# A change to a kernel

A Trainium2 kernel in Tile. Each change is traced through the code before it is run; then its result is given, and at the end why.

## The inputs

From the reference program:

~~~python
kernel_name = 'mk_adj_resnorm_d2_adj_64_8d294f'
def setup_inputs(seed: int = 0):
    np.random.seed(seed)
    _w = jnp.asarray
    def _rec_inputs():
        import jax
        import jax.numpy as jnp
        _gk = jax.random.key(seed)
        x = -0.006082 + 1.001 * jax.random.normal(jax.random.fold_in(_gk, 1), (128, 128, 64), jnp.float32)
        _a = jax.random.bernoulli(jax.random.fold_in(_gk, 2), 0.03125, (128, 128, 128))
        _a = jnp.logical_or(_a, jnp.swapaxes(_a, -1, -2))
        _a = jnp.logical_or(_a, jnp.eye(128, dtype=bool))
        _af = _a.astype(jnp.float32)
        _af = _af * jax.random.uniform(jax.random.fold_in(_gk, 3), (128, 128, 128), jnp.float32, 0.05, 4.42607)
        adj = _af
        return x, adj
    x, adj = _rec_inputs()
    def _L0_gnn_setup():
        import jax, jax.numpy as jnp
        import numpy as np
        key = jax.random.key(seed)
        ks = jax.random.split(key, 6)
        B, N, F, H, O = (2, 512, 64, 192, 64)
        x = jax.random.normal(ks[0], (B, N, F), dtype=jnp.float32)
        adj = jax.random.normal(ks[1], (B, N, N), dtype=jnp.float32)
        W1 = jax.random.normal(ks[2], (2 * F, H), dtype=jnp.float32) * (1.0 / np.sqrt(2 * F))
        b1 = jax.random.normal(ks[3], (H,), dtype=jnp.float32) * 0.02
        W2 = jax.random.normal(ks[4], (H, O), dtype=jnp.float32) * (1.0 / np.sqrt(H))
        b2 = jax.random.normal(ks[5], (O,), dtype=jnp.float32) * 0.02
        return {'x': x, 'adj': adj, 'W1': W1, 'b1': b1, 'W2': W2, 'b2': b2}
    _L0_gnn_all = _L0_gnn_setup()
    _L0_gnn_in = {k: v for k, v in _L0_gnn_all.items() if k in ('W1', 'b1', 'W2', 'b2', )}
    del _L0_gnn_all
    def _L1_gnn_setup():
        import jax, jax.numpy as jnp
        import numpy as np
        key = jax.random.key(seed)
        ks = jax.random.split(key, 8)
        B, N, D, H, O = (4, 4096, 64, 128, 64)
        feat = jax.random.normal(ks[0], (B, N, D), dtype=jnp.float32)
        adj = jax.random.uniform(ks[1], (B, N, N), dtype=jnp.float32)
        def lin(k, fan_in, fan_out):
            k1, k2 = jax.random.split(k)
            bound = 1.0 / np.sqrt(fan_in)
            W = jax.random.uniform(k1, (fan_in, fan_out), minval=-bound, maxval=bound, dtype=jnp.float32)
            b = jax.random.uniform(k2, (fan_out,), minval=-bound, maxval=bound, dtype=jnp.float32)
            return (W, b)
        W1, b1 = lin(ks[2], D, H)
        W2, b2 = lin(ks[3], H, H)
        W3, b3 = lin(ks[4], H, O)
        return {'feat': feat, 'adj': adj, 'W1': W1, 'b1': b1, 'W2': W2, 'b2': b2, 'W3': W3, 'b3': b3}
    _L1_gnn_all = _L1_gnn_setup()
    _L1_gnn_in = {k: v for k, v in _L1_gnn_all.items() if k in ('W1', 'b1', 'W2', 'b2', 'W3', 'b3', )}
    del _L1_gnn_all
    return {
        "x": x,
        "adj": adj,
        "L0_gnn_W1": _L0_gnn_in["W1"],
        "L0_gnn_b1": _L0_gnn_in["b1"],
        "L0_gnn_W2": _L0_gnn_in["W2"],
        "L0_gnn_b2": _L0_gnn_in["b2"],
        "L1_gnn_W1": _L1_gnn_in["W1"],
        "L1_gnn_b1": _L1_gnn_in["b1"],
        "L1_gnn_W2": _L1_gnn_in["W2"],
        "L1_gnn_b2": _L1_gnn_in["b2"],
        "L1_gnn_W3": _L1_gnn_in["W3"],
        "L1_gnn_b3": _L1_gnn_in["b3"],
    }
~~~

## The kernel

This version passes the check below. Parts that the changes do not touch are left out, as marked.

~~~python
from contextlib import ExitStack
import concourse.bass as bass
import concourse.tile as tile
from concourse import mybir
from concourse.masks import make_identity
from concourse._compat import with_exitstack
F32 = mybir.dt.float32
BF16 = mybir.dt.bfloat16
I32 = mybir.dt.int32
AF = mybir.ActivationFunctionType
OP = mybir.AluOpType
AX = mybir.AxisListType
# ... lines 13 to 17 left out
def gnn_kernel(ctx: ExitStack, tc: tile.TileContext, x, adj, w1, b1, w2, b2,
               v1, c1, v2, c2, v3, c3, out):
    nc = tc.nc
    B, N, F = x.shape
    H = w1.shape[1]
    O = w2.shape[1]
    H1 = v1.shape[1]
    P = 128
    HB = H // 3
    assert N == P and 2 * F == P and 2 * HB == P and H == 3 * HB and H1 == P and O == F and B % 4 == 0
    NP = B // 2
    LAY, E = [], 0
# ... lines 30 to 37 left out
    def const(shape, dt, name):
        return cpool.tile(shape, dt, name=name)
    degs = const([P, B], F32, "degs")
    with ExitStack() as fast:
        loads = fast.enter_context(tc.tile_pool(name="loads", bufs=8))
        prep = fast.enter_context(tc.tile_pool(name="prep", bufs=5))
        work = fast.enter_context(tc.tile_pool(name="work", bufs=5))
        ps_e = fast.enter_context(tc.tile_pool(name="ps_e", bufs=1, space=bass.MemoryType.PSUM))
        ps_m = fast.enter_context(tc.tile_pool(name="ps_m", bufs=1, space=bass.MemoryType.PSUM))
# ... lines 47 to 49 left out
class Flow:
# ... lines 51 to 60 left out
        self.mode = ""
# ... lines 62 to 76 left out
    def give(self, bank, event):
        self.free.append((event[0], bank))
    def _ready(self, step):
        engine, cost, after, banks, fn = step
        t = 0.0
        for ev in after:
# ... lines 83 to 95 left out
    def _switch(self, engine, mode):
        return self.CHANGE.get((self.mode, self._kind(mode)), 0.0) if engine == "PE" else 0.0
    def _rank(self, th):
        return th[0], th[1]
    def run(self):
        while self.threads:
# ... lines 102 to 105 left out
            else:
                t, th = min(ready, key=lambda r: (r[0], *self._rank(r[1])))
                first = th[4][0].split()[0].partition(":")[0]
                near = t + (self.NEAR_PE if first == "PE" else self.NEAR)
# ... lines 110 to 114 left out
            if banks:
                if not self.under_way:
                    self.free.sort(key=lambda f: f[0])
                args = [self.free.pop(0)[1] for _ in range(banks)]
            for e in engine.split():
                e, _, mode = e.partition(":")
                self.clock[e] = t + cost
                if e == "PE":
                    self.mode = self._kind(mode)
            fn(*args)
            self._next(th, ([t + cost + self.LAG], *args))
def sparse(tc, env):
    g = type("env", (), dict(env))
    nc, P, N, F, H, O, HB, H1, NP, E = (
# ... lines 129 to 137 stand in the diff
    AHEAD = 4
    DUE = {
        "prepare": (-43.06, -42.93, -39.21, -39.08, -35.87),
        "sort_x": (-26.76, -10.46, -10.33, -3.14, -3.02, 2.5, 2.63, 2.76, 2.89),
        "sort_mask": (-26.12, -25.99, -25.86, -23.42, -23.29, -23.16, -13.67, -13.28, -13.03,
                      -12.77, -2.63, -2.25, -1.99, -1.73),
        "turn": (-36.9, -36.77),
        "project_c": (-32.15, -29.32, -29.2, -29.07, -28.94, -4.17, -4.04),
        "finish": (12.64, 19.44, 19.57, 21.62, 21.75, 21.88, 22.01, 28.04, 28.17, 29.2, 33.56,
                   33.69, 33.82, 34.71, 43.31, 43.44, 44.47, 44.6, 46.52, 46.65, 48.06, 48.19,
                   59.87),
        "unit": [(-1.48, 0.96, 1.09), (2.12, 2.25, 2.37), (3.02, 3.14, 3.27), (3.66, 3.79, 3.91),
                 (4.68, 4.81, 4.94), (5.07, 5.2, 5.33), (5.97, 6.1, 6.22), (6.35, 6.48, 6.61),
                 (7.25, 11.61, 11.74)],
# ... lines 152 to 155 left out
    def begin_thread(name, p, gen):
        flow.start(ROUND * p, DUE[name], gen)
    def event(*key):
        return EV.setdefault(key, [])
    def happened(ev, *key):
        event(*key)[:] = ev
# ... lines 162 to 169 left out
    HALVES = (slice(0, P // 2), slice(P // 2, P))
    def tiled(out, lhsT, rhs, **kw):
        for h in HALVES:
            nc.tensor.matmul(out[h], lhsT[:, h], rhs, **kw)
    def upper(t):
        return t.bitcast(BF16).rearrange("p (n two) -> p n two", two=2)[:, :, 1]
    def flat(t):
        return t.rearrange("p s n -> p (s n)")
    const, temp = g.const, g.const
    SP = [0.7]
    def queued(cost):
        SP[0] = max(SP[0], max(flow.clock.values(), default=0.0)) + cost
        return [SP[0] + 2.6]
    def fetch(t, src):
        nc.sync.dma_start(t, src)
    ident = const([P, P], F32, "ident")
    identb = const([P, P], BF16, "identb")
    onesb = const([P, 2 * P], BF16, "onesb")
    mhalf = const([P, 2], F32, "mhalf")
    mone = const([P, 1], F32, "mone")
    small = const([P, P], BF16, "small")
    mtwo = const([P, HB], BF16, "mtwo")
    iotb = const([P, P], BF16, "iotb")
    iotf = const([P, P], F32, "iotf")
    prefix = const([P, P], BF16, "prefix")
    tie = const([P, P], BF16, "tie")
    jcol = const([P, 2], F32, "jcol")
    slotc = const([P, E], BF16, "slotc")
    srow = const([P, 3, P], F32, "srow")
    srow2 = const([P, P], BF16, "srow2")
    w1s = temp([P, 2, H], F32, "w1s")
    w2s = temp([P, 3, O], F32, "w2s")
# ... lines 202 to 209 stand in the diff
    v3s = const([P, O], F32, "v3s")
    b2r = const([P, O], F32, "b2r")
    b2p = const([P, O], BF16, "b2p")
    NR = 2 * O
    rows = temp([P, NR], F32, "rows")
    rowp = const([P, NR], BF16, "rowp")
    c3p = rowp
    cc = const([P, 6], F32, "cc")
    mean = temp([P, 2], F32, "mean")
    scratch = [temp([P, NR], BF16, "hi"), flat(work.tile([P, 3, N], F32, name="hm", bufs=4)), temp([P, NR], BF16, "mid"),
               temp([P, NR], BF16, "low")]
    first = const([P, NB], F32, "first")
    hit = const([P, NB], F32, "hit")
    bad = const([P, 1], BF16, "bad")
# ... lines 224 to 230 stand in the diff
    def op(engine, cost, fn, name, *after):
        ev, = yield (engine, cost, made(*after), 0, fn)
        happened(ev, "const", name)
    def halves(queue, t, src, ap):
        for s in range(2):
            queue.dma_start(t[s * F:(s + 1) * F],
                            bass.AP(tensor=src.tensor, offset=src.offset, ap=ap))
    def arrive():
        def fetch_w():
            halves(nc.scalar, w1s, g.w1, [[H, F], [F * H, 2], [1, H]])
            halves(nc.scalar, w2s, g.w2, [[O, HB], [HB * O, 3], [1, O]])
            nc.scalar.activation(mean[:, 0:1], mone, AF.Exp)
        yield from op("ACT", 4.1, fetch_w, "w2")
# ... lines 244 to 249 stand in the diff
        happened(queued(0.5), "const", "b2")
    def arrive_late():
        fetch(v2s, g.v2)
        fetch(v3s, g.v3)
        for s in range(2):
            fetch(v1d[s * F:(s + 1) * F], g.v1)
        for k, c in enumerate((g.c1, g.c2)):
            fetch(cc[:, 2 + k:3 + k], c.rearrange("(h one) -> h one", one=1))
        fetch(rows.rearrange("p (t n) -> p t n", t=2),
              bass.AP(tensor=g.c3.tensor, offset=g.c3.offset, ap=[[0, P], [0, 2], [1, O]]))
        happened(queued(2.2), "const", "v")
        happened([queued(1.6)[0] + 3.0], "const", "c")
    def parts(row, to, n):
        hi, rest, mid, low = (t[:, :n] for t in scratch)
        return [("hi", lambda e: e.tensor_copy(hi, row)),
                ("rest", lambda e: e.tensor_sub(rest, row, hi)),
                ("mid", lambda e: e.tensor_copy(mid, rest)),
                ("low", lambda e: e.tensor_sub(low, rest, mid))] + [
                    (f"{i}", lambda e, i=i, t=t: e.tensor_copy(to[32 * i:32 * i + 1, :],
                                                               t[32 * i:32 * i + 1, :]))
                    for i, t in enumerate((hi, mid, low))]
    def consts_pool():
# ... lines 272 to 283 left out
        flow.start(0.1, [0.0], consts_prefix(below))
        flow.start(DUE["sort_x"][0], [0.0], consts_slots())
    def consts_slots():
        v = nc.gpsimd
        iota = dict(allow_small_or_imprecise_dtypes=True)
        for i, (base, n, p0, p1, s) in enumerate(LAY):
# ... lines 290 to 296 left out
        yield from op("POOL", 0.2, lambda: v.memset(b2p, 0.0), "b2p0")
        for s in range(2):
            yield from op("POOL", 0.3, lambda: v.memset(v1p[:, s], 0.0), f"v1p0{s}")
    def consts_prefix(below):
        v = nc.vector
        below, pre0 = below[:, :N], below[:, N:]
        yield from op("DVE", 0.2, lambda: v.tensor_scalar(pre0, below, 0.0, None, op0=OP.is_ge),
                      "pre0", "below")
        yield from op("DVE", 0.2, lambda: v.scalar_tensor_tensor(
            prefix, below, 0.0, pre0, op0=OP.is_gt, op1=OP.add), "prefix", "pre0")
    def consts_dve():
        v = nc.vector
        yield from op("DVE", 0.2, lambda: v.memset(small, 1.0 / P), "small")
        yield from op("DVE", 0.3, lambda: v.memset(onesb, 1.0), "onesb")
        yield from op("DVE", 0.2, lambda: v.tensor_copy(identb, ident), "identb", "ident")
        yield from op("DVE", 0.15, lambda: v.tensor_scalar(jcol, jcol, 1.0 / P, None, op0=OP.mult),
# ... lines 313 to 319 stand in the diff
        yield from op("DVE", 0.1, lambda: v.memset(mtwo, -2.0), "mtwo")
        def scale():
            for p0, p1, s in BLOCKS:
# ... lines 323 to 329 stand in the diff
        yield from op("DVE", 0.25, lambda: v.tensor_scalar(wc[:, 0:H], w1s[:, 1], -1.0, None,
                                                           op0=OP.mult), "wc0", "w1")
        def transpose(t):
            for c in range(3):
                nc.tensor.transpose(t[:HB, c * P:(c + 1) * P], wc[:, c * HB:(c + 1) * HB], ident)
        ev, t = yield ("PE", 0.9, made("wc0", "ident"), 1, transpose)
        ev, = yield ("DVE", 0.5, [ev], 0, lambda: v.tensor_copy(
            wt.rearrange("h c k -> h (c k)"), t[:HB, :3 * P]))
        flow.give(t, ev)
        def product(t):
            for c in range(3):
                nc.tensor.matmul(t[:, :O], wt[:, c, :], w2s[:HB, c, :],
                                 start=(c == 0), stop=(c == 2))
        ev, t = yield ("PE", 1.0, [ev] + made("w2"), 1, product)
        ev, = yield ("DVE", 0.2, [ev], 0, lambda: v.tensor_scalar(wc[:, H:H + O], t[:, :O], 0.5,
                                                                  None, op0=OP.mult))
# ... lines 346 to 358 stand in the diff
            yield from op("POOL", 0.25, lambda: fn(nc.gpsimd), "b2" + name, *last)
            last = ["b2" + name]
        happened(event("const", "b22"), "const", "b2p")
    def consts_banks():
        def fill():
            for t in edges:
                for k in range(2):
                    nc.tensor.matmul(t[:, 2 * k * P:2 * (k + 1) * P], identb, onesb,
                                     start=(k == 0), stop=(k == 1))
        yield from op("PE", 1.7, fill, "banks", "identb", "onesb")
    def consts_late():
        v = nc.vector
# ... lines 371 to 377 stand in the diff
                nc.scalar.copy(v1p[s * F:(s + 1) * F, s, :], v1d[s * F:(s + 1) * F])
        yield from op("ACT", 0.6, v1diag, "v1p", "v", "v1p01")
        onesf = temp([P, P], F32, "onesf")
        yield from op("DVE", 0.2, lambda: v.memset(onesf, 1.0), "onesf")
        def sums(t):
            nc.tensor.matmul(t[:, O:O + 1], v2s, onesf[:, 0:1], start=True, stop=True)
            nc.tensor.matmul(t[:, :O], onesf, v3s, start=True, stop=True)
        ev, t = yield ("PE", 0.6, made("onesf", "v", "c"), 1, sums)
        c3 = rows[:, :O]
        ev, = yield ("DVE", 0.2, [ev], 0, lambda: v.tensor_sub(cc[:, 3:4], cc[:, 3:4], t[:, O:O + 1]))
        ev, = yield ("DVE", 0.2, [ev], 0, lambda: v.tensor_scalar(cc[:, 0:2], cc[:, 2:4], -1.0, None, op0=OP.mult))
        ev, = yield ("DVE", 0.2, [ev], 0, lambda: v.tensor_copy(cc[:, 4:6], cc[:, 2:4]))
        ev, = yield ("DVE", 0.2, [ev], 0, lambda: v.tensor_scalar(cc[:, 2:4], cc[:, 2:4], 1.0, None, op0=OP.add))
        happened(ev, "const", "cc")
        ev, = yield ("DVE", 0.2, [ev], 0, lambda: v.tensor_sub(c3, c3, t[:, :O]))
        flow.give(t, ev)
        for k, w in enumerate((v3s, c3)):
            m = mean[:, k:k + 1]
            for fn in (lambda: v.tensor_reduce(m, w, AX.X, OP.add),
                       lambda: v.tensor_scalar(m, m, 1.0 / O, None, op0=OP.mult),
                       lambda: v.tensor_scalar(w, w, m, None, op0=OP.subtract)):
                ev, = yield ("DVE", 0.2, [ev], 0, fn)
        ev, = yield ("DVE", 0.2, [ev], 0, lambda: v.tensor_copy(rows[:, O:], c3))
        happened(ev, "const", "v3s")
        happened(ev, "const", "rows")
        last = ["rows", "rowp0", "b2p"]
# ... lines 404 to 406 left out
        happened(event("const", "row2"), "const", "rowp")
    def load(p):
        ADJ[p] = loads.tile([P, 2, N], F32, name="adj")
        nc.sync.dma_start(ADJ[p], g.adj[2 * p:2 * p + 2].rearrange("b j k -> j b k"))
        XX[p] = loads.tile([P, 2, F], F32, name="xx", bufs=14)
        nc.sync.dma_start(XX[p], g.x[2 * p:2 * p + 2].rearrange("b j f -> j b f"))
    def prepare(p):
# ... lines 414 to 421 left out
        ev, = yield ("DVE", 0.54, [event("load", p)], 0, count)
# ... lines 423 to 427 left out
        ev, = yield ("POOL PORT", 0.32, [ev] + made("jcol"), 0, keys)
        def spread(key):
            for s in range(2):
                tiled(key[:, s * N:(s + 1) * N], degb[:, s:s + 1].to_broadcast([P, P]),
                      identb, start=True, stop=True)
        ev, key = yield ("PE:t", 0.12, [ev] + made("identb"), 1, spread)
# ... lines 434 to 440 left out
        ev, = yield ("DVE", 0.54, [ev] + made("tie"), 0, rank)
        flow.give(key, ev)
# ... lines 443 to 445 left out
                nc.vector.tensor_scalar(perm[:, s, :], iotf, pos[:, s:s + 1], None, op0=OP.is_equal)
        ev, = yield ("DVE PORT", 0.3, [ev] + made("iotf"), 0, permute)
        begin_thread("sort_x", p, sort_x(p, ev))
        begin_thread("sort_mask", p, sort_mask(p, ev))
    def sort_x(p, ev):
        d, xx, perm = S[p], XX[p], S[p]["perm"]
        def sort(xps):
            for s in range(2):
                nc.tensor.matmul(xps[s * F:(s + 1) * F, :N], xx[:, s, :], perm[:, s, :],
                                 start=True, stop=True)
        ev, xps = yield ("PE:t", 0.28, [ev], 1, sort)
        xsT = prep.tile([P, N], F32, name="xsT")
        ev, = yield ("ACT", act(N), [ev], 0, lambda: nc.scalar.copy(xsT, xps[:, :N]))
        flow.give(xps, ev)
# ... lines 460 to 495 stand in the diff
        ev, = yield ("POOL PORT", 1.05, [ev, evs], 0, lambda: nc.gpsimd.tensor_sub(corr, ea, sa))
        happened(ev, "corr", p)
    def sort_mask(p, ev):
        d, a, perm = S[p], ADJ[p], S[p]["perm"]
        def sort(t):
            for s in range(2):
                tiled(t[:, s * N:(s + 1) * N], d["mk"][:, s, :], upper(perm[:, s, :]),
                      start=True, stop=True)
            for s in range(2):
                tiled(t[:, (2 + s) * N:(3 + s) * N], upper(perm[:, s, :]), identb,
                      start=True, stop=True)
        ev, t = yield ("PE:t", 0.22, [ev], 1, sort)
        mtp = d["mtp"] = prep.tile([P, 2, N], BF16, name="mtp", bufs=7)
        permT = d["permT"] = prep.tile([P, 2, N], F32, name="permT", bufs=7)
        evm, = yield ("ACT", act(2 * N), [ev], 0, lambda: nc.scalar.copy(flat(mtp), t[:, :2 * N]))
        happened(evm, "mtp", p)
        ev, = yield ("ACT", act(2 * N), [ev], 0, lambda: nc.scalar.copy(flat(permT), t[:, 2 * N:]))
        flow.give(t, ev)
        happened(ev, "permT", p)
        ev, vps = yield ("PE:t", 0.12, [evm] + made("prefix"), 1,
                         lambda vps: tiled(vps[:, :2 * N], prefix, flat(mtp),
                                           start=True, stop=True))
        vp = prep.tile([P, 2, N], BF16, name="vp")
        ev, = yield ("ACT", act(2 * N), [ev], 0, lambda: nc.scalar.copy(flat(vp), vps[:, :2 * N]))
        flow.give(vps, ev)
        oh = d["oh"] = prep.tile([P, 2 * E], BF16, name="oh", bufs=5)
        for i, (base, n, p0, p1, sl) in enumerate(LAY):
            w = p1 - p0
            c = slice(base, base + n)
            ev, = yield ("DVE PORT", 0.08 + n / 960, [ev] + made("slotc"), 0,
                         lambda: nc.vector.tensor_tensor(
                             oh[:, 2 * base:2 * (base + n)].rearrange("p (b s w) -> p b s w", b=2, w=w),
                             vp[:, :, p0:p1].rearrange("p b (o w) -> p b o w", o=1)
                             .to_broadcast([P, 2, sl, w]),
                             slotc[:, c].rearrange("p (b s w) -> p b s w", b=1, w=w)
                             .to_broadcast([P, 2, sl, w]),
                             op=OP.is_equal))
            happened(ev, "oh", p, i)
    def turn(p):
        d, a, xx = S[p], ADJ[p], XX[p]
        def transpose(t):
            for s in range(2):
                nc.tensor.transpose(t[:, s * N:(s + 1) * N], a[:, s, :], ident)
            nc.tensor.transpose(t[:, 2 * N:3 * N], flat(xx), ident)
        ev, t = yield ("PE:x", 0.33, [event("load", p)] + made("ident"), 1, transpose)
        turned = d["turned"] = prep.tile([P, 3, N], F32, name="turned", bufs=9)
        ev, = yield ("ACT", act(3 * N), [ev], 0,
                     lambda: nc.scalar.copy(flat(turned), t[:, :3 * N]))
        flow.give(t, ev)
        happened(ev, "turned", p)
        begin_thread("project_c", p, project_c(p, ev))
    def project_c(p, ev):
        d = S[p]
        cols = H + O
        def project(*cps):
            for s in range(2):
                k = slice(s * F, (s + 1) * F)
# ... lines 553 to 561 stand in the diff
        d["cp"] = lambda i, s, c: low[:, s, c] if i == 2 else upper((cf, rest)[i][:, s, :])[:, c]
        hi = []
        for s in range(2):
            e, = yield ("ACT", act(cols), [ev], 0,
                        lambda: nc.scalar.copy(cf[:, s, :], cps[s][:, :cols]))
            hi.append(e)
        for s in range(2):
            ev, = yield ("DVE", dve(cols), [hi[s]], 0,
                         lambda: nc.vector.tensor_sub(rest[:, s, :], cps[s][:, :cols],
                                                      upper(cf[:, s, :])))
            flow.give(cps[s], ev)
        ev, = yield ("POOL PORT", 1.12, [ev], 0,
                     lambda: nc.gpsimd.tensor_sub(flat(low), flat(rest), upper(flat(rest))))
        happened(ev, "cp", p)
    LATE = NP - 1
    def norm(p, yps, ev, name, rest, shift):
        y = work.tile([P, 2, O], F32, name="y", bufs=6)
        ev, = yield ("DVE", dve(2 * O), [ev], 0,
                     lambda: nc.vector.tensor_add(flat(y), yps[:, :2 * O], flat(rest)))
        flow.give(yps, ev)
        st = work.tile([P, 2, 3], F32, name="st", bufs=12)
        ev, = yield ("DVE", 0.2, [ev], 0,
                     lambda: nc.vector.bn_stats(st.rearrange("p s t -> p (s t)"),
                                                y.rearrange("p s f -> p f s")))
        ve = work.tile([P, 2], F32, name="ve", bufs=12)
        rs = work.tile([P, 2], F32, name="rs", bufs=12)
        o = work.tile([P, 2, F], F32, name=name, bufs=6)
        def variance(v):
            v.tensor_scalar(ve, st[:, :, 2], 1.0 / F, EPS, op0=OP.mult, op1=OP.add)
        def power():
            nc.gpsimd.tensor_tensor(rs, ve, mhalf, op=OP.pow)
        def both(t):
            return t.rearrange("p (s o) -> p s o", o=1).to_broadcast([P, 2, F])
        def scale():
            t = y
            if shift:
                nc.gpsimd.tensor_sub(o, y, st[:, :, 1:2].to_broadcast([P, 2, F]))
                t = o
            nc.gpsimd.tensor_tensor(o, t, both(rs), op=OP.mult)
        def apply(v, s):
            if shift:
                v.tensor_scalar(o[:, s, :], y[:, s, :], st[:, s, 1:2], rs[:, s:s + 1],
                                op0=OP.subtract, op1=OP.mult)
            else:
                v.tensor_scalar(o[:, s, :], y[:, s, :], rs[:, s:s + 1], None, op0=OP.mult)
        if p < LATE:
            ev, = yield ("POOL", 1.1, [ev] + made("mhalf"), 0,
# ... lines 609 to 611 left out
        ev, = yield ("DVE", 0.1, [ev], 0, lambda: variance(nc.vector))
        ev, = yield ("POOL", 0.7, [ev] + made("mhalf"), 0, power)
        if shift:
            ev, = yield ("DVE", 0.4, [ev], 0, lambda: [apply(nc.vector, s) for s in range(2)])
        else:
            have = ev
            ev, = yield ("ACT", 0.3, [have], 0,
                         lambda: nc.scalar.activation(o[:, 0, :], y[:, 0, :], AF.Identity,
                                                      bias=0.0, scale=rs[:, 0:1]))
            evv, = yield ("DVE", 0.2, [have], 0, lambda: apply(nc.vector, 1))
            ev = [max(ev[0], evv[0])] + ev[1:] + evv[1:]
        return o, ev
    def elu(p, zb, ev, name, k):
        z = zb[:, :2 * N]
        c = cc[:, k:k + 1]
        zev = ev
        r = work.tile([P, 2 * N], F32, name="r", bufs=3)
        ev, = yield ("ACT", act(2 * N, 1), [ev] + made("cc"), 0,
                     lambda: nc.scalar.activation(r, z, AF.Relu, bias=c, scale=-1.0))
        e = work.tile([P, 2 * N], F32, name="e", bufs=5)
        ev, = yield ("ACT", act(2 * N), [ev], 0,
                     lambda: nc.scalar.activation(e, r, AF.Exp, scale=-1.0))
        h = work.tile([P, 2 * N], F32, name=name)
        if p < LATE:
            up = work.tile([P, 2 * N], F32, name="up", bufs=3)
            evr, = yield ("ACT", act(2 * N, 1), [zev] + made("cc"), 0,
                          lambda: nc.scalar.activation(up, z, AF.Relu, bias=cc[:, 4 + k:5 + k]))
            flow.give(zb, evr)
            ev, = yield ("POOL PORT", 0.64, [ev, evr], 0, lambda: nc.gpsimd.tensor_add(h, up, e))
            return h, ev
        ev, = yield ("DVE", dve(2 * N), [ev], 0,
                     lambda: nc.vector.scalar_tensor_tensor(h, z, cc[:, 2 + k:3 + k], e, op0=OP.add,
                                                            op1=OP.max))
        flow.give(zb, ev)
        return h, ev
    def overflow():
        v, B = nc.vector, 2 * NP
        over = slotc[:, :NB * B].rearrange("p (n b) -> p n b", n=NB)
        def before():
            for i, (p0, p1, sl) in enumerate(BLOCKS):
                v.memset(first[:, i:i + 1], float(p0))
        ev, = yield ("DVE", 0.5, [[0.0]], 0, before)
# ... lines 654 to 658 left out
        def rows_over(t):
            for i in range(NB):
                nc.tensor.matmul(t[:B, i:i + 1], over[:, i, :], onesb[:, 0:1], start=True, stop=True)
        ev, t = yield ("PE", 0.6, [ev], 1, rows_over)
        ev, = yield ("DVE", 0.1, [ev], 0, lambda: v.tensor_tensor(hit[:B], t[:B, :NB], first[:B],
                                                                  op=OP.is_gt))
        flow.give(t, ev)
        ev, = yield ("DVE", 0.1, [ev], 0, lambda: v.tensor_reduce(bad[:B], hit[:B], AX.X, OP.max))
        ev, t = yield ("PE", 0.1, [ev], 1, lambda t: nc.tensor.matmul(
            t[:1, :B], bad[:B], identb[:B, :B], start=True, stop=True))
        ev, = yield ("DVE", 0.2, [ev], 0, lambda: v.tensor_reduce(
            count, t[:1, :B].rearrange("o (n s) -> o n s", s=2), AX.X, OP.max))
        ev, = yield ("DVE", 0.2, [ev], 0, lambda: v.tensor_reduce(some, t[:1, :B], AX.X, OP.max))
        flow.give(t, ev)
    def finish(p):
        d, xx = S[p], XX[p]
        hm = work.tile([P, 3, N], F32, name="hm", bufs=4)
        late = p >= LATE
        ev, = yield ("DVE PORT" if late else "POOL PORT", 0.47 if late else 1.05,
                     [event("corr", p)] + [event("sums", p, i) for i in range(NB)], 0,
# ... lines 679 to 691 stand in the diff
        if p == NP - 1:
            due = DUE["finish"]
            flow.start(ROUND * p, [due[4]] * 4 + [due[8], due[12], due[12], due[14], due[15], due[15]],
                       overflow())
        def unsort(t):
            for s in range(2):
                tiled(t[:, s * O:(s + 1) * O], d["permT"][:, s, :], ys[:, s * O:(s + 1) * O],
                      start=True, stop=True)
        ev, t = yield ("PE:t", 0.22, [ev, event("permT", p)], 1, unsort)
        x1, ev = yield from norm(p, t, ev, "x1", xx, True)
        def aggregate(t):
            for s in range(2):
                nc.tensor.matmul(t[s * F:(s + 1) * F, :N], x1[:, s, :], d["turned"][:, s, :],
                                 start=True, stop=True)
        ev, t = yield ("PE:t", 0.22, [ev, event("turned", p)], 1, aggregate)
        agg = work.tile([P, N], F32, name="agg")
        ev, = yield ("ACT", act(N), [ev], 0, lambda: nc.scalar.copy(agg, t[:, :N]))
        flow.give(t, ev)
        def hidden1(zb):
            for s in range(2):
                tiled(zb[:, s * N:(s + 1) * N], v1p[:, s, :], agg, start=True, stop=True)
        ev, zb = yield ("PE:t", 0.43, [ev] + made("v1p"), 1, hidden1)
        h1, ev = yield from elu(p, zb, ev, "h1", 0)
        def hidden2(zb):
            tiled(zb[:, :2 * N], v2s, h1, start=True, stop=True)
        ev, zb = yield ("PE:t", 0.43, [ev], 1, hidden2)
        h2, ev = yield from elu(p, zb, ev, "h2", 1)
        def last(t):
            tiled(t[:, :2 * O], onesb[:, :P], c3p, start=True, stop=False)
            for s in range(2):
                tiled(t[:, s * O:(s + 1) * O], h2[:, s * N:(s + 1) * N], v3s,
                      start=False, stop=(s == 1))
        ev, t = yield ("PE:t", 0.3, [ev] + made("rowp", "v3s"), 1, last)
        o, ev = yield from norm(p, t, ev, "o", x1, False)
        nc.sync.dma_start(g.out[2 * p:2 * p + 2].rearrange("b j f -> j b f"), o)
    units = [(p, i) for p in range(NP) for i in range(NB)]
    def unit(u, ev):
        p, i = units[u]
        d = S[p]
        base, n, p0, p1, sl = LAY[i]
        w = p1 - p0
        e = edges[u % NE][:, :3 * n]
        ev, = yield ("ACT", 0.09 + 3 * n / 1200,
                     [ev, event("aj", p)] + made("banks"), 0,
                     lambda: nc.scalar.copy(
                         e.rearrange("p (c s w) -> p c s w", c=3, w=w),
                         d["aj"][:, :, p0:p1].rearrange("p c (o w) -> p c o w", o=1)
                         .to_broadcast([P, 3, sl, w])))
        def gather():
# ... lines 741 to 749 stand in the diff
        ev, = yield ("PE:t", 0.03 + 0.0037 * n, [ev, event("cp", p), event("oh", p, i)], 0, gather)
        def reduce():
            if "sums" not in d:
                d["sums"] = work.tile([P, 3, N], F32, name="sums")
            nc.vector.tensor_reduce(d["sums"][:, :, p0:p1],
                                    e.rearrange("p (c s w) -> p c w s", c=3, w=w),
                                    AX.X, OP.add, apply_absolute_value=True)
        ev, = yield ("DVE", 0.07 + 3 * n / 960, [ev], 0, reduce)
        happened(ev, "sums", p, i)
        return ev
    def begin(p):
        if p < NP:
            load(p)
            happened(queued(1.0), "load", p)
# ... lines 764 to 766 left out
    def begin_unit(u, ev):
        p, i = units[u]
        flow.start(ROUND * p, DUE["unit"][i], lane(u, ev))
    def lane(u, ev):
# ... lines 771 to 775 left out
        ev = yield from unit(u, ev)
        if u + NE < len(units):
            begin_unit(u + NE, ev)
# ... lines 779 to 783 left out
    flow.start(-101.0, [0.0], arrive())
    flow.start(-100.0, [0.0], consts_pool())
    flow.start(-99.0, [0.0], consts_dve())
    flow.start(-98.0, [0.0], consts_w())
    flow.start(-97.0, [0.0], consts_wad())
    flow.start(DUE["sort_x"][2], [0.0], consts_b2())
    flow.start(-95.0, [0.0], consts_banks())
    flow.start(0.0, DUE["consts_late"], consts_late())
    for k in range(NE):
        begin_unit(k, [0.0])
    arrive_late()
    flow.run()
    return K
def dense(tc, env):
    g = type("env", (), {**env, **env["K"]})
    nc, P, N, F, H, O, HB, H1, NP, B = (
        g.nc, g.P, g.N, g.F, g.H, g.O, g.HB, g.H1, g.NP, g.B)
    ident, identb, onesb = g.ident, g.identb, g.onesb
# ... lines 802 to 804 left out
    ps_e = ctx.enter_context(tc.tile_pool(name="dps_e", bufs=2, space=bass.MemoryType.PSUM))
    ps_m = ctx.enter_context(tc.tile_pool(name="dps_m", bufs=3, space=bass.MemoryType.PSUM))
    def tile_(shape, dt, name):
        return pool.tile(shape, dt, name="d_" + name)
    def misc():
        return ps_m.tile([P, 512], F32, name="d_m")
    JG = 4
    NG = N // (2 * JG)
    def constants():
        selt = tile_([2, P], F32, "selt")
        nc.gpsimd.iota(selt.rearrange("p (s m) -> p s m", s=2), pattern=[[-1, 2], [0, HB]],
                       base=0, channel_multiplier=1, allow_small_or_imprecise_dtypes=True)
        sel = tile_([2, P], BF16, "sel")
        nc.vector.tensor_scalar(sel, selt, 0.0, BIG, op0=OP.is_equal, op1=OP.mult)
        agg = tile_([P, N], F32, "agg")
        wcd = tile_([P, 3, P], F32, "wcd")
        nc.vector.memset(wcd, 0.0)
        for s in range(2):
# ... lines 823 to 829 stand in the diff
        for s in range(2):
            nc.vector.bn_stats(st[:, s, :], y[:, s, :])
        for s in range(2):
            nc.vector.bn_aggr(mv[:, s, :], st[:, s, :])
        ve = tile_([P, 2], F32, "ve")
        nc.gpsimd.tensor_scalar(ve, mv[:, :, 1], EPS, None, op0=OP.add)
        rs = tile_([P, 2], F32, "rs")
        nc.gpsimd.tensor_tensor(rs, ve, g.mhalf, op=OP.pow)
        o = tile_([P, 2, F], F32, name)
        for s in range(2):
            nc.vector.tensor_scalar(o[:, s, :], y[:, s, :], mv[:, s, 0:1], rs[:, s:s + 1],
                                    op0=OP.subtract, op1=OP.mult)
        return o
    def elu(z, name, k):
        c = g.cc[:, k:k + 1]
        r = tile_([P, 2 * N], F32, "r")
        nc.scalar.activation(r, z, AF.Relu, bias=c, scale=-1.0)
        e = tile_([P, 2 * N], F32, "e")
        nc.scalar.activation(e, r, AF.Exp, scale=-1.0)
# ... lines 849 to 855 stand in the diff
        xx = tile_([P, 2, F], F32, "xx")
        nc.sync.dma_start(xx, g.x[rows].rearrange("b j f -> j b f"))
        mk = tile_([P, 2, N], BF16, "mk")
        nc.vector.tensor_scalar(mk, a, 0.0, -1.0, op0=OP.is_gt, op1=OP.add)
        mrow = tile_([2, N, N], BF16, "mrow")
        for s in range(2):
            nc.sync.dma_start(mrow[s:s + 1], mk[:, s, :])
        deg = tile_([P, 2], F32, "deg")
        nc.vector.tensor_reduce(deg, mk, AX.X, OP.add)
        nc.vector.tensor_scalar(deg, deg, float(N), None, op0=OP.add)
        t = misc()
        nc.tensor.transpose(t[:, 0:N], xx.rearrange("p s f -> p (s f)"), ident)
        xT = tile_([P, N], F32, "xT")
        nc.scalar.copy(xT, t[:, 0:N])
        def project(ws):
            t = misc()
            for c in range(3):
                nc.tensor.matmul(t[:, c * N:(c + 1) * N], ws[:, c, :], xT, start=True, stop=True)
            return t[:, :3 * N].rearrange("p (c n) -> p c n", c=3)
        cps = project(wcd)
        cp = tile_([P, 3, 3, N], BF16, "cp")
        nc.scalar.copy(cp[:, 0], cps)
        r1 = tile_([P, 3, N], F32, "r1")
# ... lines 879 to 885 stand in the diff
        t = misc()
        for s in range(2):
            nc.tensor.transpose(t[:, s * N:(s + 1) * N], a[:, s, :], ident)
        adjT = tile_([P, 2, N], F32, "adjT")
        nc.vector.tensor_copy(adjT.rearrange("p s n -> p (s n)"), t[:, :2 * N])
        hm = tile_([P, 3, N], F32, "hm")
        for c in range(3):
            for q in range(NG):
                j0 = q * 2 * JG
                e = ps_e.tile([P, 2 * JG, N], F32, name="d_e")
                for b in range(2):
                    k = slice(b * JG, (b + 1) * JG)
                    nc.tensor.matmul(e[:, k], sel, mrow[:, j0 + b * JG:j0 + (b + 1) * JG, :],
                                     start=True, stop=False)
                    for i in range(3):
                        nc.tensor.matmul(e[:, k], identb,
                                         cp[:, i, c:c + 1, :].to_broadcast([P, JG, N]),
                                         start=False, stop=(i == 2))
                jk = junk.tile([P, 2 * JG, N], F32, name="d_jk")
                js = slice(j0, j0 + 2 * JG)
                nc.vector.tensor_tensor(jk, e, aj[:, c, js].rearrange("p (j o) -> p j o", o=1)
                                        .to_broadcast([P, 2 * JG, N]), op=OP.add)
                nc.scalar.activation(jk, jk, AF.Relu)
                nc.vector.tensor_reduce(hm[:, c, js], jk, AX.X, OP.add)
        nc.vector.tensor_scalar(hm, hm, 2.0, None, op0=OP.mult)
# ... lines 911 to 917 stand in the diff
                                           t[:, s * O:(s + 1) * O], op0=OP.mult, op1=OP.add)
        nc.gpsimd.tensor_add(y, y, xx)
        x1 = norm(y, "x1")
        t = misc()
        for s in range(2):
            nc.tensor.matmul(t[s * F:(s + 1) * F, :N], x1[:, s, :], adjT[:, s, :],
                             start=True, stop=True)
        nc.scalar.copy(agg, t[:, :N])
        z = misc()[:, :2 * N]
        for s in range(2):
            nc.tensor.matmul(z[:, s * N:(s + 1) * N], g.v1p[:, s, :], agg,
                             start=True, stop=True)
        h1 = elu(z, "h1", 0)
        z = misc()[:, :2 * N]
        nc.tensor.matmul(z, g.v2s, h1, start=True, stop=True)
        h2 = elu(z, "h2", 1)
        t = misc()[:, :2 * O]
        nc.tensor.matmul(t, onesb[:, :P], g.c3p,
                         start=True, stop=False)
        nc.tensor.matmul(t, ident, x1.rearrange("p s o -> p (s o)"), start=False, stop=False)
        for s in range(2):
            nc.tensor.matmul(t[:, s * O:(s + 1) * O], h2[:, s * N:(s + 1) * N], g.v3s,
                             start=False, stop=(s == 1))
        y2 = tile_([P, 2, O], F32, "y2")
# ... lines 942 to 944 left out
    with tc.If(nc.values_load(g.some, min_val=0, max_val=P) > 0):
        consts = constants()
        with tc.For_i(0, NP, 1) as p:
            with tc.If(nc.values_load(g.count[:, bass.ds(p, 1)], min_val=0, max_val=P) > 0):
                pair(p, *consts)
# ... lines 950 to 952 left out
def kernel(**inputs):
# ... lines 954 to 964 left out
    for i, (shape, dtype) in enumerate(_OUTS):
# ... lines 966 to 972 left out
~~~

## The check

Each version is built for the chip and then run in the instruction-level simulator with its race detector on. The run must end, and the outputs must be finite and agree with the reference within bounds. A version can fail by a data race, a semaphore race, a deadlock, NaN or inf, wrong values, a read of memory that it has not written, or a refusal by the build. The simulator fills memory that was never written with NaN and refuses most reads of bytes that still belong to an earlier tile. Tile gives a tile its slot at its first write; tiles of one tag take their slots in the order in which the code first writes them, while other ready work may be reordered; a deadlock over slots is found when the kernel is built.

## Change 1, to the kernel above

~~~diff
--- before.py
+++ after.py
@@ -129,9 +129,9 @@
         g.nc, g.P, g.N, g.F, g.H, g.O, g.HB, g.H1, g.NP, g.E)
     LAY, NB = g.LAY, g.NB
     loads, prep, work, ps_m = g.loads, g.prep, g.work, g.ps_m
-    NE = 4
+    NE = 3
     edges = [g.ps_e.tile([P, 512], F32, name=f"e{i}") for i in range(NE)]
-    flow = Flow([ps_m.tile([P, 512], F32, name=f"m{i}") for i in range(4)])
+    flow = Flow([ps_m.tile([P, 512], F32, name=f"m{i}") for i in range(5)])
     ADJ, XX, S = {}, {}, {}
     EV = {}
     ROUND = 11.1651
@@ -202,8 +202,10 @@
     b1c = const([P, 3], F32, "b1c")
     wt = work.tile([P, 3, N], F32, name="sums")[:HB]
     wc = const([P, H + O], F32, "wc")
-    wad = const([P, 3, P], F32, "wad")
-    w2d = const([P, 3, 2, O], F32, "w2d")
+    wa = const([P, H], F32, "wa")
+    b1n = const([P, 2], F32, "b1n")
+    w2h = const([P, O], F32, "w2h")
+    w2t = const([P, 2, O], F32, "w2t")
     v1d = temp([P, H1], F32, "v1d")
     v1p = const([P, 2, H1], F32, "v1p")
     v2s = const([P, H1], F32, "v2s")
@@ -224,7 +226,7 @@
     count = const([1, NP], I32, "count")
     some = const([1, 1], I32, "some")
     K = dict(count=count, some=some, ident=ident, identb=identb, onesb=onesb, mhalf=mhalf, mone=mone,
-             b1c=b1c, wc=wc, wad=wad, w2d=w2d, v1p=v1p, v2s=v2s, v3s=v3s, b2r=b2r, cc=cc,
+             b1c=b1c, wc=wc, wa=wa, w2s=w2s, v1p=v1p, v2s=v2s, v3s=v3s, b2r=b2r, cc=cc,
              c3p=c3p)
     def made(*names):
         return [event("const", name) for name in names]
@@ -244,6 +246,10 @@
         happened([4.0], "const", "w1")
         happened([5.0], "const", "w2")
     def arrive_next():
+        fetch(b1n[:, 0:1], bass.AP(tensor=g.b1.tensor, offset=g.b1.offset, ap=[[1, P], [1, 1]]))
+        for s in range(2):
+            fetch(b1n[s * HB:(s + 1) * HB, 1:2],
+                  bass.AP(tensor=g.b1.tensor, offset=g.b1.offset + P, ap=[[1, HB], [1, 1]]))
         halves(nc.sync, b1c, g.b1, [[1, HB], [HB, 3]])
         fetch(b2r, bass.AP(tensor=g.b2.tensor, offset=g.b2.offset, ap=[[0, P], [1, O]]))
         happened(queued(1.4), "const", "b1")
@@ -313,7 +319,6 @@
                       "jcol", "jcol0")
         yield from op("DVE", 0.15, lambda: v.tensor_scalar(tie, iotb, 1.0 / P, None, op0=OP.mult),
                       "tie", "iotb")
-        yield from op("DVE", 0.4, lambda: v.memset(wad, 0.0), "wad0")
         flow.start(DUE["sort_x"][0], [0.0], consts_more())
     def consts_more():
         v = nc.vector
@@ -323,7 +328,7 @@
                 v.memset(srow2[:, p0:p1], 2.0 * s)
         yield from op("DVE", 0.6, scale, "srow2")
         yield from op("DVE", 0.1, lambda: v.memset(mhalf, -0.5), "mhalf")
-        yield from op("DVE", 0.4, lambda: v.memset(w2d, 0.0), "w2d0")
+        yield from op("DVE", 0.4, lambda: v.memset(w2t, 0.0), "w2d0")
         yield from op("DVE", 0.2, lambda: v.memset(rowp, 0.0), "rowp0")
     def consts_w():
         v = nc.vector
@@ -346,13 +351,7 @@
         flow.give(t, ev)
         happened(ev, "const", "wc")
     def consts_wad():
-        def diag():
-            for s in range(2):
-                k = slice(s * F, (s + 1) * F)
-                nc.vector.tensor_add(wad[k, :, s * HB:(s + 1) * HB],
-                                     w1s[k, 0].rearrange("k (c h) -> k c h", c=3),
-                                     w1s[k, 1].rearrange("k (c h) -> k c h", c=3))
-        yield from op("DVE", 0.6, diag, "wad", "w1", "wad0")
+        yield from op("DVE", 0.3, lambda: nc.vector.tensor_add(wa, w1s[:, 0], w1s[:, 1]), "wad", "w1")
     def consts_b2():
         last = ["b2", "b2p0"]
         for name, fn in parts(b2r, b2p, O):
@@ -371,7 +370,8 @@
         def w2diag():
             for s in range(2):
                 h = slice(s * HB, (s + 1) * HB)
-                v.tensor_scalar(w2d[h, :, s, :], w2s[h], 0.5, None, op0=OP.mult)
+                v.tensor_scalar(w2h[h], w2s[h, s], 0.5, None, op0=OP.mult)
+                v.tensor_scalar(w2t[h, s], w2s[h, 2], 0.5, None, op0=OP.mult)
         yield from op("DVE", 0.5, w2diag, "w2d", "w2", "w2d0")
         def v1diag():
             for s in range(2):
@@ -460,36 +460,41 @@
         yield from project_a(p, xsT, ev)
     def project_a(p, xsT, ev):
         d = S[p]
-        def project(aps):
-            for c in range(3):
-                tiled(aps[:, c * N:(c + 1) * N], wad[:, c, :], xsT, start=True, stop=True)
-        ev, aps = yield ("PE:t", 0.66, [ev] + made("wad"), 1, project)
+        def project(a0, a1):
+            for t, s, c, h, at in ((a0, 0, 0, 0, 0), (a0, 0, 1, 1, 0), (a1, 1, 0, 0, 0),
+                                   (a1, 1, 1, 1, 0), (a0, 0, 2, 0, N), (a0, 1, 2, 1, N)):
+                k = slice(s * F, (s + 1) * F)
+                nc.tensor.matmul(t[HALVES[h], at:at + N], wa[k, c * HB:(c + 1) * HB], xsT[k],
+                                 start=True, stop=True)
+        ev, a0, a1 = yield ("PE:r", 0.45, [ev] + made("wad"), 2, project)
         aj = d["aj"] = prep.tile([P, 3, N], F32, name="aj", bufs=6)
         def bias():
-            for c in range(3):
-                nc.scalar.activation(aj[:, c, :], aps[:, c * N:(c + 1) * N], AF.Identity,
-                                     bias=b1c[:, c:c + 1])
+            for c, (t, at, k) in enumerate(((a0, 0, 0), (a1, 0, 0), (a0, N, 1))):
+                nc.scalar.activation(aj[:, c, :], t[:, at:at + N], AF.Identity,
+                                     bias=b1n[:, k:k + 1])
         ev, = yield ("ACT", 0.77, [ev] + made("b1"), 0, bias)
-        flow.give(aps, ev)
+        flow.give(a0, ev)
+        flow.give(a1, ev)
         happened(ev, "aj", p)
         have = ev
         sa = prep.tile([P, 3, N], F32, name="sa", bufs=3)
         evs, = yield ("POOL PORT", 1.0, [have] + made("srow"), 0, lambda: nc.gpsimd.tensor_mul(sa, aj, srow))
         def short(eb):
             mtp = d["mtp"]
-            for s in range(2):
-                nc.tensor.matmul(eb[s * HB:(s + 1) * HB, :N], small[:, :HB], srow2,
+            for h in HALVES:
+                nc.tensor.matmul(eb[h, :3 * N].rearrange("p (c n) -> p c n", c=3), small[:, :HB],
+                                 srow2.rearrange("p (c n) -> p c n", c=1).to_broadcast([P, 3, N]),
                                  start=True, stop=False)
-            for s in range(2):
-                nc.tensor.matmul(eb[s * HB:(s + 1) * HB, :N], mtwo, mtp[:, s, :],
-                                 start=False, stop=True)
-        ev, eb = yield ("PE:t", 0.13, [have, event("mtp", p)] + made("srow2", "small", "mtwo"), 1,
+            for h in HALVES:
+                nc.tensor.matmul(eb[h, :2 * N], mtwo, flat(mtp), start=False, stop=False)
+            for s, h in enumerate(HALVES):
+                nc.tensor.matmul(eb[h, 2 * N:3 * N], mtwo, mtp[:, s, :], start=False, stop=True)
+        ev, eb = yield ("PE:t", 0.33, [have, event("mtp", p)] + made("srow2", "small", "mtwo"), 1,
                         short)
         ea = prep.tile([P, 3, N], F32, name="ea", bufs=3)
         ev, = yield ("DVE", dve(3 * N), [ev], 0,
                      lambda: nc.vector.scalar_tensor_tensor(
-                         ea, aj, 0.0, eb[:, :N].rearrange("p (c n) -> p c n", c=1)
-                         .to_broadcast([P, 3, N]),
+                         ea, aj, 0.0, eb[:, :3 * N].rearrange("p (c n) -> p c n", c=3),
                          op0=OP.max, op1=OP.mult))
         flow.give(eb, ev)
         corr = d["corr"] = prep.tile([P, 3, N], F32, name="corr", bufs=7)
@@ -553,9 +558,11 @@
                 for h in HALVES:
                     nc.tensor.matmul(cps[s][h, :cols], d["turned"][k, 2, h], wc[k, :],
                                      start=True, stop=False)
+        ev, *cps = yield ("PE:r", 0.43, [ev] + made("wc"), 2, project)
+        def bias():
             for s in range(2):
                 tiled(cps[s][:, H:cols], onesb[:, :P], b2p, start=False, stop=True)
-        ev, *cps = yield ("PE:r PE:t", 0.6, [ev] + made("wc", "b2p", "onesb"), 2, project)
+        ev, = yield ("PE:t", 0.06, [ev] + made("b2p", "onesb"), 0, bias)
         cf = prep.tile([P, 2, cols], F32, name="cf", bufs=6)
         rest = prep.tile([P, 2, cols], F32, name="rest", bufs=6)
         low = prep.tile([P, 2, cols], BF16, name="low", bufs=6)
@@ -679,13 +686,14 @@
                      lambda: (nc.vector if late else nc.gpsimd).tensor_sub(hm, d["sums"], d["corr"]))
         def project(yb):
             cp, mtp = d["cp"], d["mtp"]
-            for c in range(3):
-                tiled(yb[:, :2 * O], hm[:, c, :], flat(w2d[:, c]), start=(c == 0), stop=False)
+            tiled(yb[:, :2 * O], hm[:, 2, :], flat(w2t), start=True, stop=False)
+            for s in range(2):
+                tiled(yb[:, s * O:(s + 1) * O], hm[:, s, :], w2h, start=False, stop=False)
             for s in range(2):
                 for i in range(3):
                     tiled(yb[:, s * O:(s + 1) * O], mtp[:, s, :], cp(i, s, slice(H, H + O)),
                           start=False, stop=(s == 1 and i == 2))
-        ev, yb = yield ("PE:t", 0.85, [ev] + made("w2d"), 1, project)
+        ev, yb = yield ("PE:t", 0.65, [ev] + made("w2d"), 1, project)
         ys = work.tile([P, 2 * O], F32, name="ys")
         ev, = yield ("ACT", act(2 * O), [ev], 0, lambda: nc.scalar.copy(ys, yb[:, :2 * O]))
         flow.give(yb, ev)
@@ -741,9 +749,10 @@
             cp, oh = d["cp"], d["oh"]
             for k in range(3):
                 for c in range(3):
-                    for s in range(2):
-                        nc.tensor.matmul(e[s * HB:(s + 1) * HB, c * n:(c + 1) * n],
-                                         cp(k, s, slice(c * HB, (c + 1) * HB)),
+                    for h in range(2):
+                        s, chunk = (c, h) if c < 2 else (h, 2)
+                        nc.tensor.matmul(e[HALVES[h], c * n:(c + 1) * n],
+                                         cp(k, s, slice(chunk * HB, (chunk + 1) * HB)),
                                          oh[:, 2 * base + s * n:2 * base + (s + 1) * n],
                                          start=False, stop=(k == 2), skip_group_check=True)
         flow.under_way = u < len(units) - 14
@@ -823,7 +832,16 @@
             k = slice(s * F, (s + 1) * F)
             nc.vector.tensor_copy(wcd[k, :, s * HB:(s + 1) * HB],
                                   g.wc[k, 0:H].rearrange("k (c h) -> k c h", c=3))
-        return sel, agg, wcd
+        wad = tile_([P, 3, P], F32, "wad")
+        nc.vector.memset(wad, 0.0)
+        w2d = tile_([P, 3, 2, O], F32, "w2d")
+        nc.vector.memset(w2d, 0.0)
+        for s in range(2):
+            k = slice(s * F, (s + 1) * F)
+            nc.vector.tensor_copy(wad[k, :, s * HB:(s + 1) * HB],
+                                  g.wa[k].rearrange("k (c h) -> k c h", c=3))
+            nc.vector.tensor_scalar(w2d[k, :, s, :], g.w2s[k], 0.5, None, op0=OP.mult)
+        return sel, agg, wcd, wad, w2d
     def norm(y, name):
         st = tile_([P, 2, 6], F32, "st")
         mv = tile_([P, 2, 2], F32, "mv")
@@ -849,7 +867,7 @@
         h = tile_([P, 2 * N], F32, name)
         nc.vector.scalar_tensor_tensor(h, z, g.cc[:, 2 + k:3 + k], e, op0=OP.add, op1=OP.max)
         return h
-    def pair(p, sel, agg, wcd):
+    def pair(p, sel, agg, wcd, wad, w2d):
         rows = bass.ds(2 * p, 2)
         a = tile_([P, 2, N], F32, "adj")
         nc.sync.dma_start(a, g.adj[rows].rearrange("b j k -> j b k"))
@@ -879,7 +897,7 @@
         nc.vector.tensor_sub(r1, cps, cp[:, 0])
         nc.gpsimd.tensor_copy(cp[:, 1], r1)
         nc.gpsimd.tensor_sub(cp[:, 2], r1, cp[:, 1])
-        aps = project(g.wad)
+        aps = project(wad)
         aj = tile_([P, 3, N], F32, "aj")
         for c in range(3):
             nc.scalar.activation(aj[:, c, :], aps[:, c, :], AF.Identity, bias=g.b1c[:, c:c + 1])
@@ -911,7 +929,7 @@
         y = tile_([P, 2, O], F32, "y")
         t = misc()
         for c in range(3):
-            nc.tensor.matmul(t[:, :2 * O], hm[:, c, :], g.w2d[:, c].rearrange("p s o -> p (s o)"),
+            nc.tensor.matmul(t[:, :2 * O], hm[:, c, :], w2d[:, c].rearrange("p s o -> p (s o)"),
                              start=(c == 0), stop=(c == 2))
         for s in range(2):
             nc.vector.scalar_tensor_tensor(y[:, s, :], g.b2r, deg[:, s:s + 1],
~~~

### Trace

1. The hunks, in order.
- `NE` 4 to 3, `flow` banks 4 to 5: pools `ps_e`, `ps_m`.
- Constants `wad`, `w2d` replaced by `wa` [128,192], `b1n` [128,2], `w2h` [128,64], `w2t` [128,2,64].
- `K` exports `wa`, `w2s`.
- `arrive_next`: three DMAs into `b1n`.
- Memset of `wad` removed; memset of `w2d` becomes memset of `w2t`.
- `consts_wad`: one `tensor_add` into `wa`.
- `w2diag` writes `w2h` and `w2t`.
- `project_a`: six K=64 matmuls into two banks `a0`, `a1`; `bias` reads them with `b1n`; `short` fills `eb[:, :3 * N]`; `ea` reads it without broadcast.
- `project_c`: the `b2p` matmuls become their own step.
- `finish.project` uses `w2t`, `w2h`.
- `gather`: new mapping of (c, h) to graph and chunk.
- `dense`: builds `wad`, `w2d` locally and passes them to `pair`.

2. PSUM space. Each tile is [128,512] fp32, 2 KiB, one bank: 3 + 5 = 8 banks, as 4 + 4 before. `consts_banks` loops over `edges` and `edges[u % NE]` follows `NE`, so all three edge banks are filled in columns 0..511 before the `start=False` gathers. In SBUF the constants lose 3072 bytes and gain 768 + 8 + 256 + 512. The pool of `dense` is declared in lines left out, so no total is formed.

3. Who writes the new names? `wa` is written whole by `tensor_add(wa, w1s[:, 0], w1s[:, 1])`, all [128,192], all starting at partition 0. `halves` puts the same data on both partition halves, so `wa[k]` is W1 top plus W1 bottom for either s. `b1n[:, 0:1]` gets b1[0..127]; `b1n[s*64:(s+1)*64, 1:2]` gets b1[128..191] for s = 0 and 1, ending exactly at H = 192. `w2h[h]` is written for both halves: partition p holds 0.5·W2[p] for p in 0..127. `w2t` is zeroed, then `w2t[h, s]` gets 0.5·W2[128..191]. No byte is read unwritten. `temp` is `g.const`, so `w2s` still lives when `dense` reads it.

4. The new layout of `aj`, from the six tuples, with N = 128 and `xsT` holding graph s on partitions 64s..64s+63:
- M1: `a0[0:64, 0:128]`, rows 0..63, chunk 0.
- M2: `a0[64:128, 0:128]`, rows 0..63, chunk 1.
- M3: `a1[0:64, 0:128]`, rows 64..127, chunk 0.
- M4: `a1[64:128, 0:128]`, rows 64..127, chunk 1.
- M5: `a0[0:64, 128:256]`, rows 0..63, chunk 2.
- M6: `a0[64:128, 128:256]`, rows 64..127, chunk 2.

So `aj[:, 0]` is graph 0 with hidden 0..127, `aj[:, 1]` is graph 1 with hidden 0..127, and `aj[:, 2]` is hidden 128..191 with graph s on half s. The bias columns 0, 0, 1 match. Do the repeated `start=True` flags harm anything? They clear bits, not data, and nothing accumulates here, so the values survive.

5. Do writes from different row tiles meet in one bank? `lhsT` and `rhs` are both sliced by `k`, so the row tile is 0 for M1, M2, M5 and 64 for M3, M4, M6. `a1` receives only row tile 64. `a0` receives M1, M2, M5 from row tile 0 and M6 from row tile 64. M5 and M6 are neighbours in the queue and write the same bank on different partitions. M2 and M6 write the same bank and the same quadrants, partitions 64..127, at columns 0..127 and 128..255.

The Trainium skill, "PSUM — Partial Sum Buffer", states that different row tiles may not access one bank at the same time and that software must synchronise them. It also states that two such writes of one tiling mode into one bank × quadrant raise the collision error, and that a different address in the same bank × quadrant is no protection. The Trainium skill, "TensorE: Matmul & The Clock Gate", states that matmuls start and end in program order but that those on distinct row groups run concurrently, a few nanoseconds apart. Program order is therefore not exclusion.

What separates M6 from M2 and M5? All six sit in one `project` call with no reader of `a0` between them. M6 has the operands `wa` and `xsT`, which M1 already waited for. Its columns and partitions overlap no earlier write. Tile gives two TensorE instructions on one bank queue order only, which does not suffice across row tiles of one tiling mode. No printed line places a semaphore there. By contrast `project_c` sends row tile s to its own bank `cps[s]`. M6 is an unordered write into `a0`, issued for every p from 0 to 63.

One limit on this finding: the adjacent pair M5/M6 differs in quadrant, and the same-quadrant pair M2/M6 has three matmuls between them. Those three matmuls are not a wait.

6. `short`. The first pair writes `eb[h, 0:384]` with `start=True` on each half; 384 fp32 fit a bank, and the halves are separate quadrants, so neither clears the other's bits. The second pair adds `mtwo`ᵀ·`flat(mtp)` into columns 0..255, which is graph 0 then graph 1 and matches c = 0, 1. The third pair adds graph s on half s in columns 256..383, matching c = 2. All have K = 128, so there is a single row tile. `ea` reads exactly 384 written columns. The writer of `srow` is left out.

7. `gather`. For c = 0: s = 0, chunk = h. For c = 1: s = 1, chunk = h. For c = 2: s = h, chunk 2. The `oh` slice follows s. This is the layout of step 4, and every (h, c) block gets its three parts k = 0..2.

8. `finish.project`. `hm[:, 2, :]` against `flat(w2t)` opens columns 0..127 on each half with `start=True`; the block-diagonal `w2t` routes graph s to columns 64s..64s+63. Then `hm[:, s, :]` against `w2h` adds hidden 0..127 for graph s. The sum covers all 192 hidden units per graph.

9. `project_c`. The banks `cps` stay held until `flow.give(cps[s], ev)`, so matmuls scheduled between the two steps go to other banks and leave these bits set. The bias still accumulates. A second step that takes two banks draws on five; the part of `Flow` that tests bank counts is left out.

10. `dense`. `wad[k, :, s*64:(s+1)*64]` is [64,3,64], copied from `g.wa[k]` rearranged to [64,3,64] over a zero fill. `w2d[k, :, s, :]` comes from `g.w2s[k]`. Both rebuild the removed constants, and `b1c` is still loaded.

11. Weighing. Shapes, first writes and arithmetic close in steps 2 to 4 and 6 to 10. The one fault left is step 5: M6, from row tile 64, shares bank `a0` with M2 and M5 from row tile 0, with only queue order between them, from the first pair of graphs on. The forecast is a PSUM bank conflict reported as a data race; a pass is possible only if the spacing of M2 and M6 counts as order.

Verdict before the run: it fails with a data race (chance of passing: 30 in 100).

### Result

The version failed with a data race.

~~~text
PsumBankConflict: PSUM bank conflict (core 0): PE WRITE(m1_80) and the earlier PE WRITE(m1_80) both use PSUM bank 4, partitions 64-95, and nothing orders them: the earlier instruction is PE instruction #165 and engine PE is only synchronized with PE instructions through #148. PSUM collision: two Tensor Engine matmuls from different row tiles (stationary operands at SBUF partitions 0 and 64, tiling mode 64x64) write the same PSUM bank quadrant (partitions 64-127 and 64-127) without ordering. The PE array runs different row tiles of one tiling mode concurrently; on trn2 this is NRT error 1004 (PSUM_COLLISION) at 4 or more fp32 columns per matmul and silently wrong sums at 1-2 columns.
Prior Instruction I-459 :  PE Matmult out=[dt.float32@m1_80_set+32768:[[512, 64], [1, 128]]] in=[dt.float32@xsT_268_set:[[128, 64], [1, 128]], dt.float32@wa_104_set+64:[[192, 64], [1, 64]]] start_tensor_calc=True stop_tensor_calc=True tile_size=(64, 64) tile_position=(0, 64) 
Current Instruction I-463 :  PE Matmult out=[dt.float32@m1_80_set+32896:[[512, 64], [1, 128]]] in=[dt.float32@xsT_268_set+8192:[[128, 64], [1, 128]], dt.float32@wa_104_set+12416:[[192, 64], [1, 64]]] start_tensor_calc=True stop_tensor_calc=True tile_size=(64, 64) tile_position=(64, 64)  update:S[PE_49]+=6
~~~

## Trying a fix

Step 5 already found this fault. `I-459`, PE instruction #165 at `tile_position=(0, 64)`, is M2; `I-463` at `(64, 64)` is M6. Both write `m1_80` on partitions 64-127, while PE is synchronized only through #148. M6 needs `a1`, the bank of row tile 64.

~~~diff
--- before.py
+++ after.py
@@ -463,5 +463,5 @@
         def project(a0, a1):
             for t, s, c, h, at in ((a0, 0, 0, 0, 0), (a0, 0, 1, 1, 0), (a1, 1, 0, 0, 0),
-                                   (a1, 1, 1, 1, 0), (a0, 0, 2, 0, N), (a0, 1, 2, 1, N)):
+                                   (a1, 1, 1, 1, 0), (a0, 0, 2, 0, N), (a1, 1, 2, 1, N)):
                 k = slice(s * F, (s + 1) * F)
                 nc.tensor.matmul(t[HALVES[h], at:at + N], wa[k, c * HB:(c + 1) * HB], xsT[k],
@@ -470,7 +470,8 @@
         aj = d["aj"] = prep.tile([P, 3, N], F32, name="aj", bufs=6)
         def bias():
-            for c, (t, at, k) in enumerate(((a0, 0, 0), (a1, 0, 0), (a0, N, 1))):
-                nc.scalar.activation(aj[:, c, :], t[:, at:at + N], AF.Identity,
-                                     bias=b1n[:, k:k + 1])
+            for q, c, t, at, k in ((slice(0, P), 0, a0, 0, 0), (slice(0, P), 1, a1, 0, 0),
+                                   (HALVES[0], 2, a0, N, 1), (HALVES[1], 2, a1, N, 1)):
+                nc.scalar.activation(aj[q, c, :], t[q, at:at + N], AF.Identity,
+                                     bias=b1n[q, k:k + 1])
         ev, = yield ("ACT", 0.77, [ev] + made("b1"), 0, bias)
         flow.give(a0, ev)
~~~

`a0` now receives only row tile 0 and `a1` only row tile 64, as `cps` does in `project_c`. The two `N`-column halves are read from the banks that hold them, so `aj` keeps its layout and every byte read is written. The bank count stays 2; `bias` gains a fourth activation on 64 partitions. The remaining risk is a fault that the early stop hid, such as in the split `project_c` or in `gather`; the recount of both found none. Chance of passing: 86 in 100.

The patched version passed the check.

The pass confirms that giving `a1` to M6 removes the conflict, with no fault hidden behind it on the paths that the check ran; it does not confirm the patched version on a chip, where it was not run. The patch cures the fault, keeps the change and gives up nothing but a fourth activation. "M6 needs `a1`" is too strong: a third bank or a wait would also do. "as `cps` does" holds for `project` alone: `bias` adds 128-row matmuls. No run tested a hunk alone.

## Why change 1 failed

The rule is in the message and in the Trainium skill, "PSUM — Partial Sum Buffer": different row tiles of one tiling mode may not write one bank × quadrant without software ordering. Before the change `project_a` used `tiled` with all 128 rows of `wad`, so its matmuls had one row tile. On a chip such unordered writes raise error 1004 when they overlap, at 128 columns; whether these two overlap, three matmuls apart, is not run.

The trace in hindsight. Step 5 decided it, and steps 3, 4 and 5 hold. The result settles the doubt of steps 5 and 11: three matmuls in between do not count as order in the check. The neighbours M5 and M6, on different quadrants, were not the pair reported. The patched version's pass supports the layout and arithmetic of steps 3, 4 and 6 to 9, in the simulator only. Steps 2, 6 and 9 rested partly on left-out lines (the `dense` pool, the writer of `srow`, the bank test in `Flow`) and said so.

To carry over. When a change slices the operands of matmuls by partition so that they fall on different row tiles, list for each PSUM bank and 32-partition quadrant the row tiles that write it. Two row tiles of one tiling mode on one quadrant of a bank need separate banks or quadrants, or a wait or an explicit drain between them, since disjoint columns and a few matmuls in between do not order them.
